# A change to a kernel

A Trainium2 kernel in raw Bass. Each change is traced through the code before it is run; then its result is given, and at the end why.

## The inputs

From the reference program:

~~~python
kernel_name = 'mk_xattn_ffn_d2_seqx_r8_d02bc0'
~~~

The reference program's inputs, by name, type and shape:

~~~text
x: float32 [64, 64, 256]
ctx_2048: float32 [64, 64, 256]
L0_xattn_Wq: float32 [64, 64]
L0_xattn_bq: float32 [64]
L0_xattn_Wk: float32 [64, 64]
L0_xattn_bk: float32 [64]
L0_xattn_Wv: float32 [64, 64]
L0_xattn_bv: float32 [64]
L0_xattn_Wo: float32 [64, 64]
L0_xattn_bo: float32 [64]
L0_ffn_W_router: float32 [256, 64]
L0_ffn_W_gate: float32 [64, 256, 96]
L0_ffn_W_up: float32 [64, 256, 96]
L0_ffn_W_down: float32 [64, 96, 256]
L1_xattn_Wq: float32 [64, 64]
L1_xattn_bq: float32 [64]
L1_xattn_Wk: float32 [64, 64]
L1_xattn_bk: float32 [64]
L1_xattn_Wv: float32 [64, 64]
L1_xattn_bv: float32 [64]
L1_ffn_router_weight: float32 [256, 64]
L1_ffn_gate_proj: float32 [64, 256, 96]
L1_ffn_up_proj: float32 [64, 256, 96]
L1_ffn_down_proj: float32 [64, 96, 256]
~~~

## The kernel

This version passes the check below. Parts that the changes do not touch are left out, as marked.

~~~python
from contextlib import ExitStack
import numpy as np
import concourse.bass as bass
from concourse import mybir
F32 = mybir.dt.float32
BF16 = mybir.dt.bfloat16
I32 = mybir.dt.int32
U32 = mybir.dt.uint32
ALU = mybir.AluOpType
ACT = mybir.ActivationFunctionType
AX = mybir.AxisListType
P = 128
B, C, T = 64, 64, 256
NH, HC = 8, 8
PAIRS = B // 2
TOKENS = B * C
E, I, K = 64, 96, 8
CAP = 2 * (512 * K) // E
TILES0 = TOKENS * K // P + E
UNITS = 16
GROUPS = 4
SLOTS = 8
SLOTS_Q = ((0, 0, 1, 3), (1, 3, 1, 2), (2, 5, 1, 1))
SLOTS_K = ((0, 1, 2, 3), (1, 0, 4, 2), (2, 2, 1, 1))
MAXROW = 6 * HC
SCALE = float(HC) ** -0.5
EPS = 1e-5
STRIDE = TOKENS
DISPATCH = E * STRIDE
LAST = STRIDE - P
CLEARS = E
CLEAR_AT = 4
CHOSEN = float(1 << 19)
ULP = 23 - 19
WIDTH = 2 * 2 * I + T
EARLY = 12
SOON, LATER = 10, 8
FIRST = EARLY + SOON + LATER
AHEAD = 9
LAG = dict(load=0, comb=1, front=2, stack=3, smax=4, attn=5, back=6, route=7, place=8, post=9)
STEPS = PAIRS + LAG["post"]
FB = 8
PACK = 4
BITS = 6
ZERO_ODD = 64
ODD_EVERY = 7
NB = 3
PACE = ((6, 8, 10, 12, 14, 0, 2, 4), (2, 3, 4, 5, 6, 7, 8, 9))
AT_ONCE = 5
FULL = 6
PRODUCTS = (0, 1, 2, 3)
ADDED, TWO, ONE, ALL, MOMENTS = (4, 5, 7, 8), 6, 7, 9, (10, 11)
def units_of_products(s0):
    if s0 >= FULL:
        return PRODUCTS
    return (12, 13, 14, 15) if s0 == FULL - 2 else (8, 9, 10, 11)
def units_of_sum(s0):
    if s0 >= FULL:
        return ADDED, TWO, ONE, ALL, MOMENTS
    if s0 == FULL - 1:
        return (10, 11, 13, 14), 12, 13, 15, (15, 15)
    return (0,) * 4, 0, 0, 0, (0, 0)
AHEAD_OF_ROOTS = 5
MISC = {
    layer: [("mT1", "attn"), ("RK", "place"), ("V", "smax"), ("K", "front"), ("OT0", "back"), ("OT1", "back"),
            ("Q", "front"), ("NT", "back"), ("mT0", "smax"), ("XT", "route"), *last]
    for layer, last in enumerate(((("WO", "back"), ("LG", "route")), (("LG", "route"), ("LIST", "post"))))
}
class Step:
    def __init__(self, layer, s0, it=0):
        self.L, self.s0, self.it = layer, s0, it
    def on(self, stage):
        return 0 <= self.s0 - LAG[stage] < PAIRS
    def buf(self, stage):
        return (self.s0 - LAG[stage]) % NB
    def pair(self, stage):
        return self.s0 - LAG[stage] + self.it * 3
    def n(self, stage, per=1, extra=None):
        t0 = self.s0 - LAG[stage] + PAIRS * self.L
        extra = per if extra is None else extra
        return self.it * (3 * per) + (per * t0 + extra)
    def nbuf(self, stage, per=16):
        b = self.buf(stage)
        uses = len([t for t in range(PAIRS) if t % NB == b])
        t0 = self.s0 - LAG[stage]
        return self.it * per + per * (uses * self.L + t0 // NB + 1)
    def n1(self, stage, per=1, extra=None):
        extra = per if extra is None else extra
        return self.it * (3 * per) + (per * (self.s0 - LAG[stage]) + extra)
    def nbuf1(self, stage, per=16):
        return self.it * per + per * ((self.s0 - LAG[stage]) // NB + 1)
    def roots(self):
        return self.s0 - LAG["front"] + 1 + self.L * (STEPS - LAG["front"] - 2)
    def before(self, item):
        names = [name for name, _ in MISC[self.L]]
        i = names.index(item)
        bank, s = i % 2, self.s0
        while s >= 0:
            i -= 2
            if i < 0:
                i, s = i + len(names), s - 1
            if (self.L, s, names[i]) == (1, FULL - 2, "Q"):
                continue
            if 0 <= s - LAG[MISC[self.L][i][1]] < PAIRS and s >= 0:
                return bank, MISC[self.L][i], Step(self.L, s, self.it)
        return bank, None, None
def steps(layer, body):
    for s in range(STEPS):
        body(Step(layer, s))
def row(t, n=P):
    return bass.ds(t * n, n)
def build(nc, x, ctx, tables, wts, out):
    stack = ExitStack()
    with stack:
        def sb(name, shape, dt=F32):
            return stack.enter_context(nc.sbuf_tensor(name, shape, dt))
        def sem(name):
            return stack.enter_context(nc.semaphore(name))
        def sems(name, n=NB):
            return [sem(f"{name}{i}") for i in range(n)]
        def dram(name, shape, dt=F32):
            return nc.dram_tensor(name, shape, dt).ap()
        stack_d = [[dram(f"{n}_stack_d{b}", (SLOTS, P, T), BF16) for b in range(NB)] for n in "qk"]
        x1_d = dram("x1_d", (TOKENS, T))
        x2_d = dram("x2_d", (TOKENS, T))
        xs_d = dram("xs_d", (DISPATCH, T))
        xn_d = dram("xn_d", (TOKENS + P, T + E))
        odd_d = dram("odd_d", (TOKENS + P, T))
        y0_d = dram("y0_d", (TILES0 * P, T))
        psS = [stack.enter_context(nc.psum_tensor(f"psS{i}", [P, 512], F32)) for i in range(3)]
        psE = [stack.enter_context(nc.psum_tensor(f"psE{i}", [P, 512], F32)) for i in range(2)]
        psO = stack.enter_context(nc.psum_tensor("psO", [P, 512], F32))
        psM = [stack.enter_context(nc.psum_tensor(f"psM{i}", [P, 512], F32)) for i in range(2)]
        ident = sb("ident", [P, P])
        ones = sb("ones", [P, P], BF16)
        tri = sb("tri", [P, P], BF16)
        tri0 = sb("tri0", [P, P], BF16)
        iota_e = sb("iota_e", [P, E])
        iota_i = sb("iota_i", [P, P], I32)
        part1 = sb("part1", [P, 1])
        base0 = sb("base0", [P, E])
        one_row = sb("one_row", [P, T], BF16)
        tally = [sb(f"tally{i}", [P, 2, E]) for i in range(2)]
        total = tally[1][:, 1, :]
        id_acc = sb("id_acc", [P, E])
        power = sb("power", [P, 2])
        part_i = sb("part_i", [P, 1], I32)
        slot_i = sb("slot_i", [P, 3], I32)
        base_i = sb("base_i", [P, E], I32)
        slotk = sb("slotk", [P, 3])
        row_all = sb("row_all", [P, PAIRS * K], I32)
        guard = sb("guard", [1, 1], I32)
        guard_f = sb("guard_f", [P, 4, E])
        top_all = sb("top_all", [P, PAIRS * K])
        w_all = sb("w_all", [P, PAIRS * K])
        idx_e = sb("idx_e", [P, E], I32)
        wbd1 = {n: sb(f"proj_{n}1", [P, P]) for n in "qkv"}
        bias = sb("bias", [P, 9])
        bias_c = sb("bias_c", [P, 9])
        wr = [sb(f"router{L}", [P, 2, E]) for L in range(2)]
        mv = sb("mv", [P, 2, 2])
        cnt = sb("cnt", [P, 8, E])
        cnti = sb("cnti", [P, E], I32)
        cumT = sb("cumT", [E, P])
        tri_f = sb("tri_f", [E, E])
        cmp_ = sb("cmp_", [P, 3, E])
        cmpm = sb("cmpm", [P, 3, E])
        owner = sb("owner", [P, 4, 3])
        tabrow = sb("tabrow", [1, TILES0], I32)
        tabpack = sb("tabpack", [1, TILES0 // PACK], I32)
        tab_e = sb("tab_e", [1, TILES0 // PACK, PACK])
        tab_p = sb("tab_p", [1, TILES0 // PACK])
        att = ExitStack()
        def ab(name, shape, dt=F32):
            return att.enter_context(nc.sbuf_tensor(name, shape, dt))
        cos = ab("cos", [P, T])
        sin = ab("sin", [P, T])
        wbd = [{n: ab(f"proj_{n}0", [P, P]) for n in "qrksvo"}, wbd1]
        wcmp = ab("wcmp", [P, 9, C])
        xin = [ab(f"xin{b}", [P, T]) for b in range(NB)]
        x2 = [ab(f"x2_{b}", [P, T]) for b in range(NB)]
        ctx_t = [ab(f"ctx{b}", [P, T]) for b in range(NB)]
        xres = [ab(f"xres{b}", [P, T]) for b in range(NB)]
        xn = [ab(f"xn{b}", [P, T]) for b in range(NB)]
        pad = ab("pad", [P, 2, T], BF16)
        rope = ab("rope", [P, 2, 2, T])
        qk = [ab(f"qk{b}", [P, 2, T]) for b in range(NB)]
        rem = ab("rem", [P, 2, T])
        parts = [ab(f"parts{b}", [P, 2, 3, T], BF16) for b in range(NB)]
        mx = [ab(f"mx{b}", [P, 2, 16]) for b in range(NB)]
        mhi = [ab(f"mhi{h}", [16, P], BF16) for h in range(2)]
        mlo = [ab(f"mlo{h}", [16, P], BF16) for h in range(2)]
        v = [ab(f"v{b}", [P, 2, UNITS, 32]) for b in range(NB)]
        osb = ab("osb", [P, GROUPS, T])
        rec = ab("rec", [P, 2, UNITS])
        nrm = ab("nrm", [P, 2, P])
        nt = ab("nt", [P, T])
        x1 = [ab(f"x1_{b}", [P, T]) for b in range(NB)]
        stats = ab("stats", [P, 2, 6])
        ve = ab("ve", [P, 2])
        below = ab("below", [P, 2])
        rstd = ab("rstd", [P, 2, 2])
        xr = [ab(f"xr{b}", [P, T + E]) for b in range(NB)]
        xT = ab("xT", [P, 2, P])
        logit = ab("logit", [P, E])
        rest = ab("rest", [P, E])
        top = [ab(f"top{b}", [P, 8]) for b in range(NB)]
        topi = [ab(f"topi{b}", [P, 8], U32) for b in range(NB)]
        mask = [ab(f"mask{b}", [P, E], BF16) for b in range(NB)]
        ntop = ab("ntop", [P, 1])
        ex = ab("ex", [P, E])
        exm = ab("exm", [P, E])
        den = ab("den", [P, 2])
        chosen = [ab(f"chosen{b}", [P, K]) for b in range(NB)]
        ranks = ab("ranks", [P, 2, K], I32)
        fields = ab("fields", [P, 2, K], I32)
        rank_at = ab("rank_at", [P, P], BF16)
        expert_at = ab("expert_at", [P, E])
        hotr = ab("hotr", [P, K, P], BF16)
        hote = ab("hote", [P, 2, K, E], BF16)
        yg = ab("yg", [P, K, T])
        ys = ab("ys", [P, K, T])
        zf = xr[0]
        below_these = nc.sbuf_bytes_remaining
        q2 = [ab(f"q2_{b}", [P, 8, T], BF16) for b in range(NB)]
        k2 = [ab(f"k2_{b}", [P, 8, 2 * T], BF16) for b in range(NB)]
        prob = [ab(f"prob{g}", [P, 4, 512]) for g in range(3)]
        assert nc.sbuf_bytes_remaining >= 4 * EARLY * WIDTH and below_these >= 4 * FIRST * WIDTH
        att.close()
        ffn = ExitStack()
        def fb(name, shape, dt=F32):
            return ffn.enter_context(nc.sbuf_tensor(name, shape, dt))
        xg = [fb(f"xg{b}", [P, T + E]) for b in range(FB)]
        idx = [fb(f"idx{b}", [P, 1], I32) for b in range(FB)]
        xgT = [fb(f"xgT{b}", [P, 2, P]) for b in range(2)]
        sil = [fb(f"sil{b}", [P, I]) for b in range(2)]
        hid = [fb(f"hid{b}", [P, I]) for b in range(2)]
        hT = [fb(f"hT{b}", [I, P]) for b in range(2)]
        y_all = fb("y_all", [P, FB, T])
        y = [y_all[:, b, :] for b in range(FB)]
        idx_s = [fb(f"idx_s{b}", [P, 1], I32) for b in range(FB)]
        wcol = [fb(f"wcol{b}", [P, 1]) for b in range(FB)]
        match = fb("match", [P, K, K])
        fhot = fb("fhot", [P, K, E])
        rowd = fb("rowd", [P, PAIRS * K])
        expert_i = fb("expert_i", [P, PAIRS * K], I32)
        expert = fb("expert", [P, PAIRS * K])
        spare = (nc.sbuf_bytes_remaining - 4 * E * WIDTH) // 4
        if spare > 0:
            fb("spare", [P, spare])
        wt = fb("wt", [P, E, WIDTH])
        ffn.close()
        s_bar = sem("s_bar")
        s_pool_set, s_vec_set = sem("s_pool_set"), sem("s_vec_set")
        s_clear, s_pad = sem("s_clear"), sem("s_pad")
        d_small, d_setup, d_table = sem("d_small"), sem("d_setup"), sem("d_table")
        d_x, d_ctx, d_xres = sems("d_x"), sems("d_ctx"), sems("d_xres")
        d_parts, d_stack = sems("d_parts"), sems("d_stack")
        d_max = [sems("d_maxa"), sems("d_maxb")]
        d_x2, d_x1, d_xn, d_sent = sems("d_x2"), sems("d_x1"), sems("d_xn"), sems("d_sent")
        d_yg = sems("d_yg", 2)
        s_guard = sem("s_guard")
        s_comb = sem("s_comb")
        s_mvx, s_mvr, s_rstd = sem("s_mvx"), sem("s_mvr"), sem("s_rstd")
        s_xn, s_xr = sem("s_xn"), sem("s_xr")
        s_qp, s_kp, s_qr, s_kr, s_qk = (sem(n) for n in ("s_qp", "s_kp", "s_qr", "s_kr", "s_qk"))
        s_p1, s_rem, s_p2, s_p3 = (sem(n) for n in ("s_p1", "s_rem", "s_p2", "s_p3"))
        s_score, s_max = sem("s_score"), sem("s_max")
        s_mhi, s_mT, s_mlo = sems("s_mhi", 2), sems("s_mT", 2), sems("s_mlo", 2)
        s_st, s_exp = sem("s_st"), sem("s_exp")
        s_pv, s_oev = sem("s_pv"), sem("s_oev")
        s_vp, s_v = sem("s_vp"), sem("s_v")
        s_ot, s_nrm = sems("s_ot", 2), sems("s_nrm", 2)
        s_ntp, s_nt, s_wo, s_x1 = (sem(n) for n in ("s_ntp", "s_nt", "s_wo", "s_x1"))
        s_xtp, s_xT, s_lgp, s_logit = (sem(n) for n in ("s_xtp", "s_xT", "s_lgp", "s_logit"))
        s_top, s_ntop, s_mask, s_rkp = (sem(n) for n in ("s_top", "s_ntop", "s_mask", "s_rkp"))
        s_tot, s_ex, s_chosen, s_wk, s_wall = (
# ... lines 278 to 291 left out
        block = stack.enter_context(nc.Block())
        def barrier(eng, k):
            eng.drain().then_inc(s_bar, 1)
            eng.wait_ge(s_bar, 5 * k)
        def wait(eng, semaphore, value):
            if not isinstance(value, int) or value > 0:
                eng.wait_ge(semaphore, value)
        def hold(eng, semaphore, value):
            wait(eng, semaphore, value)
        def uses_of(b):
            return len([t for t in range(PAIRS) if t % NB == b])
        def last(st, stage, per=1, back=1):
            return st.n(stage, per, per * (1 - back))
        def lastbuf(st, stage, per=16):
            return st.nbuf(stage, per) - per
        FREE = dict(mT0=s_mlo[0], mT1=s_mlo[1], V=s_v, OT0=s_nrm[0], OT1=s_nrm[1], Q=s_qr, K=s_kr,
                    NT=s_nt, WO=s_x1, XT=s_xT, LG=s_logit, RK=s_tot, LIST=s_list)
        def bank(pe, st, item):
            at, before, then = st.before(item)
            if before:
                name, stage = before
                if name == "LIST":
                    pe.wait_ge(s_list, then.n1(stage))
                elif name == "NT" and st.L == 1:
                    pe.wait_ge(s_x1, then.n(stage))
                else:
                    pe.wait_ge(FREE[name], then.n(stage))
            return psM[at]
        def over_k(tile):
            return tile[:, :].unsqueeze(1).broadcast_to((P, K, tile.shape[1]))
        def over_e(tile, n=E):
            return tile.unsqueeze(2).broadcast_to((P, K, n))
        def head_cols(tile, o, n):
            return tile[:, :].rearrange("p (h r) -> p h r", r=32)[:, :, o:o + n]
        def item_bank(L, name):
            return [n for n, _ in MISC[L]].index(name) % 2
        FLAG = dict(idx=0, gather=4, X=8, GU=9, H=10, D=11)
        JOBS = (TILES0, E)
        class Slot:
            def __init__(self, layer, s0, it=0):
                self.L, self.s0, self.it = layer, s0, it
            def on(self, stage):
                return 0 <= self.s0 - FLAG[stage] < JOBS[self.L]
            def job(self, stage):
                return self.s0 - FLAG[stage] + self.it * FB
            def pair_job(self, stage):
                return (self.s0 - FLAG[stage]) // 2 + self.it * (FB // 2)
            def buf(self, stage, n=FB):
                return (self.s0 - FLAG[stage]) % n
            def n(self, stage, back=0):
                return self.it * FB + (self.s0 - FLAG[stage] + 1 - back + (JOBS[0] if self.L else 0))
            def nbuf0(self, stage, back=0):
                return self.it * 16 + 16 * ((self.s0 - FLAG[stage]) // FB + 1 - back)
        def slots(layer, body, look_up=None, before=None, aside=None, table=None):
            end = JOBS[layer] + FLAG["D"]
            table = {} if table is None else table
            for s in range(end):
                if look_up and s % FB == 0:
                    look_up(table, s)
                if before and s % FB == 0 and 0 < s <= E:
                    before(s // FB - 1)
                body(Slot(layer, s), table)
                if aside and s // FB < PAIRS:
                    aside(s // FB, s % FB)
        def first_rows(table, s):
            lo, hi = len(table), min(s + 2 * FB - FLAG["gather"], TILES0)
            if lo < hi:
                _, values = nc.values_load_multi_w_load_instructions(
                    tabrow[0:1, lo:hi], engines=(mybir.EngineType.SP,), min_val=0, max_val=DISPATCH - P,
                    skip_runtime_bounds_check_because="the table is clamped")
                table.update(zip(range(lo, hi), values))
        def experts(table, s):
            lo, hi = len(table), min(s + 2 * FB, TILES0)
            if lo < hi:
                _, words = nc.values_load_multi_w_load_instructions(
                    tabpack[0:1, lo // PACK:hi // PACK], engines=(mybir.EngineType.PE,),
                    min_val=0, max_val=(1 << PACK * BITS) - 1,
                    skip_runtime_bounds_check_because="four experts of six bits")
                for n in range(lo, hi):
                    table[n] = (words[(n - lo) // PACK] >> (n % PACK * BITS)) & (E - 1)
        def load_weights(eng, layer, e):
            at = E - 1 - e
            eng.dma_start(wt[:, at, 0:4 * I], wts["gu"][layer][:, e, :]).then_inc(d_w[e // FB], 16)
            eng.dma_start(wt[0:I, at, 4 * I:WIDTH], wts["dn"][layer][:, e, :]).then_inc(d_w[e // FB], 16)
        def load_soon(sp, first, n):
            sp.wait_ge(s_max, UNITS * PAIRS)
            sp.wait_ge(s_exp, UNITS * PAIRS)
            sp.wait_ge(s_pv, 4 * PAIRS)
            for e in range(first, first + n):
                load_weights(sp, 0, e)
        def clear_end(eng, engine):
            eng.wait_ge(s_guard, 1)
            eng.wait_ge(d_zero, 16 * CLEARS)
            _, ends = nc.values_load_multi_w_load_instructions(
                guard[0:1, 0:1], engines=(engine,), min_val=0, max_val=DISPATCH - P,
                skip_runtime_bounds_check_because="the row is clamped")
            eng.dma_start(xs_d[bass.ds(ends[0], P), :], xn_d[TOKENS:TOKENS + P, 0:T]).then_inc(d_small, 16)
# ... lines 389 to 404 left out
        def by_channel(eng, dst, src):
            for c in range(HC):
                part = src.rearrange("(j c r) t -> c j r t", j=2, r=8)[c]
                eng.dma_start(dst[2 * HC * c:2 * HC * (c + 1), :], part).then_inc(d_table, 16)
        @block.sync
        def _(sp):
# ... lines 411 to 415 left out
            def load_x(st):
                b, t = st.buf("load"), st.pair("load")
                hold(sp, s_xn, last(st, "load", back=NB))
                sp.dma_start(xin[b][:, :], (x, x1_d)[st.L][row(t), :]).then_inc(d_x[b], 16)
            def load_ctx(st):
                b, t = st.buf("comb"), st.pair("comb")
                hold(sp, s_vp, last(st, "comb", back=NB))
                sp.dma_start(ctx_t[b][:, :], ctx[row(t), :]).then_inc(d_ctx[b], 16)
            load_x(Step(0, LAG["load"]))
            load_ctx(Step(0, LAG["comb"]))
            by_channel(sp, cos, tables[0])
            barrier(sp, 1)
            zeros = xn_d[TOKENS:TOKENS + P, 0:T]
            def set_up():
                sp.wait_ge(s_pad, 2)
                for b in range(NB):
                    sp.dma_start(stack_d[0][b][6:8, :, :].rearrange("s p t -> p s t"),
                                 pad[:, 1:2, :].broadcast_to((P, 2, T))).then_inc(d_setup, 16)
                    sp.dma_start(stack_d[1][b][6:8, :, :].rearrange("s p t -> p s t"),
                                 pad[:, :, :]).then_inc(d_setup, 16)
                sp.wait_ge(s_pool_set, 1)
                sp.dma_start(xn_d[TOKENS:TOKENS + P, :], zf[:, :]).then_inc(d_setup, 16)
                sp.dma_start(out[TOKENS:TOKENS + P, :], zf[:, 0:T]).then_inc(d_setup, 16)
            def body(st):
                L = st.L
                first = L == 0 and st.s0 == 0
                if st.on("load") and not first:
                    load_x(st)
                if first:
                    set_up()
                if st.on("attn"):
                    b, t = st.buf("attn"), st.pair("attn")
                    hold(sp, s_x1, last(st, "attn", back=NB))
                    if L == 1:
                        hold(sp, d_x2[b], st.nbuf1("attn"))
                    sp.dma_start(xres[b][:, :], (x, x2_d)[L][row(t), :]).then_inc(d_xres[b], 16)
                if st.on("post") and L == 1:
                    b, t = st.buf("post"), st.pair("post")
                    hold(sp, s_wall, st.n1("post"))
                    sp.dma_start(xn_d[row(t), :], xr[b][:, :]).then_inc(d_xn[b], 16)
                if st.on("stack"):
                    b = st.buf("stack")
                    hold(sp, s_p3, st.n("stack"))
                    hold(sp, d_stack[b], lastbuf(st, "stack", 16 * 4))
                    for i, slots_of in enumerate((SLOTS_Q, SLOTS_K)):
                        for part, first, step, n in slots_of:
                            to = stack_d[i][b][first, :, :]
                            sp.dma_start(bass.AP(to.tensor, to.offset, [[T, P], [step * P * T, n], [1, T]]),
                                         parts[b][:, i, part:part + 1, :].broadcast_to((P, n, T)))\
                              .then_inc(d_parts[b], 16)
                if st.on("attn"):
                    b = st.buf("attn")
                    for i, (part, made) in enumerate(((mhi[1], s_mhi[1]), (mlo[1], s_mlo[1]))):
                        sp.wait_ge(made, st.n("attn"))
                        sp.dma_start(q2[b][MAXROW + i:MAXROW + i + 65:64, 4:8, :].rearrange("p g t -> p (g t)"),
                                     part[:, :]).then_inc(d_max[1][b], 16)
                if st.on("comb") and (L == 1 or st.s0 > LAG["comb"]):
                    load_ctx(st)
                if st.on("stack"):
                    b = st.buf("stack")
                    hold(sp, s_st, last(st, "stack", UNITS, back=NB))
                    hold(sp, d_parts[b], st.nbuf("stack", 16 * 6))
                    if st.s0 == LAG["stack"]:
                        if L == 0:
                            sp.wait_ge(d_setup, 16 * (2 + 2 * NB))
                        else:
                            sp.wait_ge(s_clear, 2)
                    for hh in range(2):
                        for i, dst in enumerate((q2[b][64 * hh:64 * hh + 64, :, :],
                                                 k2[b][64 * hh:64 * hh + 64, :, hh * T:(hh + 1) * T])):
                            row0 = stack_d[i][b][0, HC * hh, :]
                            sp.dma_start(dst, bass.AP(row0.tensor, row0.offset,
                                                      [[2 * HC * T, SLOTS * HC], [T, 8], [1, T]]))\
                              .then_inc(d_stack[b], 16)
                summed = Step(1, st.s0 - 1)
                if L == 1 and summed.on("comb"):
                    b, t = summed.buf("comb"), summed.pair("comb")
                    hold(sp, s_x2, summed.n1("comb"))
                    sp.dma_start(x2_d[row(t), :], x2[b][:, :]).then_inc(d_x2[b], 16)
                if L == 0 and 0 <= st.s0 - CLEAR_AT < PAIRS:
                    for e in (2 * (st.s0 - CLEAR_AT), 2 * (st.s0 - CLEAR_AT) + 1):
                        sp.dma_start(xs_d[bass.ds(e * STRIDE + LAST, P), :], zeros).then_inc(d_zero, 16)
                if st.on("smax"):
                    b = st.buf("smax")
                    for i, (part, made) in enumerate(((mhi[0], s_mhi[0]), (mlo[0], s_mlo[0]))):
                        sp.wait_ge(made, st.n("smax"))
                        sp.dma_start(q2[b][MAXROW + i:MAXROW + i + 65:64, 0:4, :].rearrange("p g t -> p (g t)"),
                                     part[:, :]).then_inc(d_max[0][b], 16)
                if st.on("back"):
                    b, t = st.buf("back"), st.pair("back")
                    hold(sp, s_x1, st.n("back"))
                    sp.dma_start((x1_d, out)[L][row(t), :], x1[b][:, :]).then_inc(d_x1[b], 16)
                if L == 0 and st.s0 == LAG["back"] + PAIRS - 1:
                    load_soon(sp, EARLY, SOON)
            for L in range(2):
                steps(L, body)
                if L == 0:
                    load_soon(sp, EARLY + SOON, LATER)
                for b in range(NB):
                    sp.wait_ge(d_x1[b], 16 * (L + 1) * uses_of(b))
                    if L == 1:
                        sp.wait_ge(d_xn[b], 16 * uses_of(b))
                if L == 0:
                    clear_end(sp, mybir.EngineType.SP)
                    sp.wait_ge(s_r3, 2)
                    table = {}
                    first_rows(table, 0)
                barrier(sp, 2 + 2 * L)
                if L == 0:
                    slots(L, sp_slot, first_rows, table=table)
                    for b in range(FB):
                        sp.wait_ge(d_y[b], 16 * TILES0 // FB)
                barrier(sp, 3 + 2 * L)
        @block.gpsimd
        def _(pool):
            g = nc.gpsimd
            g.memset(ident[:, :], 0.0)
            g.memset(zf[:, :], 0.0)
            g.memset(one_row[:, :], 1.0)
            g.memset(power[:, :], -0.5)
            g.iota(iota_i[:, :], [[1, P]], base=0, channel_multiplier=0)
            pool.drain().then_inc(s_pool_set, 1)
            pool.wait_ge(s_pool_set, 1)
            g.affine_select(out=ident[:, :], in_=ident[:, :], compare_op=ALU.not_equal, fill=1.0,
                            base=0, pattern=[[-1, P]], channel_multiplier=1)
            g.affine_select(out=tri[:, :], in_=one_row[:, 0:P], compare_op=ALU.is_gt, fill=0.0,
                            base=0, pattern=[[1, P]], channel_multiplier=-1)
            g.iota(part_i[:, 0:1], [[0, 1]], base=0, channel_multiplier=1)
            g.iota(slot_i[:, :], [[P, 3]], base=0, channel_multiplier=1)
            g.iota(base_i[:, :], [[STRIDE, E]], base=0, channel_multiplier=0)
            pool.drain().then_inc(s_pool_set, 1)
            for b in range(NB):
                g.memset(k2[b][:, :, :].bitcast(F32), 0.0)
            barrier(pool, 1)
            def body(st):
                L = st.L
                def paced(unit):
                    if st.on("attn"):
                        hold(pool, s_exp, st.n("attn", UNITS, unit + 1))
                def scatter(k, unit):
                    stage = "place" if k < AT_ONCE else "post"
                    if not st.on(stage):
                        return
                    b = st.buf(stage)
                    if k == 0:
                        hold(pool, s_posi, st.n1(stage))
                        if st.s0 == LAG[stage] + PAIRS - 1:
                            pool.wait_ge(d_zero, 16 * CLEARS)
                    paced(unit)
                    g.indirect_dma_start(xs_d[:, :], bass.IndirectOffsetOnAxis(row_all[:, row(st.pair(stage) * K + k, 1)], 0),
                                         xr[b][:, 0:T], None).then_inc(d_sent[b], 16)
                def gather(st, k, unit):
                    if not st.on("load"):
                        return
                    if st.s0 > LAG["load"]:
                        if k < 4:
                            hold(pool, s_comb, st.n1("load", 4, k + 1 - 4))
                        else:
                            hold(pool, s_sum, st.n1("load", 4, k - 3 - 4))
                    if st.on("attn"):
                        paced(unit)
                    g.indirect_dma_start(yg[:, k, :], None, y0_d[:, :],
                                         bass.IndirectOffsetOnAxis(row_all[:, row(st.pair("load") * K + k, 1)], 0))\
                     .then_inc(d_yg[k // 4], 16)
                def roots():
                    if not (st.on("front") or st.on("route")):
                        return
                    if st.on("front"):
                        pool.wait_ge(s_mvx, st.n("front"))
                    if st.on("route"):
                        pool.wait_ge(s_mvr, st.n("route"))
                    done = 4 * (st.roots() - 1)
                    wait(pool, s_rstd, done)
                    g.tensor_scalar(ve[:, :], mv[:, :, 1], EPS, None, ALU.add).then_inc(s_rstd, 1)
                    g.tensor_scalar(below[:, :], mv[:, :, 0], -1.0, None, ALU.mult).then_inc(s_rstd, 1)
                    pool.wait_ge(s_rstd, done + 2)
                    g.tensor_tensor(rstd[:, 0, :], ve[:, :], power[:, :], ALU.pow).then_inc(s_rstd, 1)
                    pool.wait_ge(s_rstd, done + 3)
                    g.tensor_tensor(rstd[:, 1, :], below[:, :], rstd[:, 0, :], ALU.mult).then_inc(s_rstd, 1)
                def rotated():
                    if not st.on("front"):
                        return
                    b = st.buf("front")
                    hold(pool, s_qr, st.n("front"))
                    hold(pool, s_kr, st.n("front"))
                    g.tensor_tensor(qk[b][:, :, :], rope[:, 0, :, :], rope[:, 1, :, :], ALU.add).then_inc(s_qk, 1)
                def remainder():
                    if not st.on("front"):
                        return
                    b = st.buf("front")
                    if L == 0:
                        hold(pool, s_qk, st.n("front"))
                    hold(pool, s_p1, st.n("front"))
                    if L == 1:
                        hold(pool, s_qr, st.n("front"))
                    hold(pool, s_p3, last(st, "front"))
                    g.tensor_tensor(rem[:, :, :], qk[b][:, :, :], parts[b][:, :, 0, :], ALU.subtract).then_inc(s_rem, 1)
                def third_part():
                    if not st.on("front"):
                        return
                    b = st.buf("front")
                    hold(pool, s_p2, st.n("front"))
                    hold(pool, s_rem, st.n("front"))
                    g.tensor_tensor(parts[b][:, :, 2, :], rem[:, :, :], parts[b][:, :, 1, :], ALU.subtract).then_inc(s_p3, 1)
                roots()
                if L == 0:
                    for k in (5, 6, 7):
                        scatter(k, PACE[L][k])
                    scatter(0, PACE[L][0])
                    rotated()
                    for k in (1, 2):
                        scatter(k, PACE[L][k])
                    remainder()
                    scatter(3, PACE[L][3])
                    third_part()
                    scatter(4, PACE[L][4])
                else:
                    if 0 < st.s0 < FULL:
                        for k in range(AHEAD_OF_ROOTS, K):
                            gather(Step(1, st.s0 - 1), k, 0)
                    if st.s0 >= FULL:
                        for k in range(K):
                            gather(st, k, PACE[L][k])
                    elif st.s0 == FULL - 1:
                        for k in range(4):
                            gather(st, k, 0)
                    remainder()
                    third_part()
                    if st.s0 < FULL - 1:
                        for k in range(AHEAD_OF_ROOTS):
                            gather(st, k, 0)
                    elif st.s0 == FULL - 1:
                        for k in range(4, K):
                            gather(st, k, 0)
            def slot_body(st, table):
                L = st.L
                if st.on("gather"):
                    b = st.buf("gather")
                    hold(pool, s_idx, st.n("gather") - JOBS[0])
                    hold(pool, s_xp, st.n("gather", FB))
                    hold(pool, s_wcol, st.n("gather", FB) - JOBS[0])
                    g.indirect_dma_start(xg[b][:, :], None, xn_d[:, :],
                                         bass.IndirectOffsetOnAxis(idx[b][:, 0:1], 0)).then_inc(d_xg[b], 16)
                if st.on("D"):
                    b = st.buf("D")
                    hold(pool, s_y, st.n("D"))
                    odd = st.buf("D", 2)
                    hold(pool, d_acc[odd], st.pair_job("D") * 16)
                    g.indirect_dma_start((out, odd_d)[odd][:, :], bass.IndirectOffsetOnAxis(idx_s[b][:, 0:1], 0),
                                         y[b], None, compute_op=ALU.add).then_inc(d_acc[odd], 16)
            for L in range(2):
                steps(L, body)
                if L == 0:
                    for b in range(NB):
                        pool.wait_ge(d_sent[b], 16 * K * uses_of(b))
                barrier(pool, 2 + 2 * L)
                if L == 1:
                    pool.wait_ge(d_zero, 16 * (CLEARS + PAIRS + 1))
                    pool.wait_ge(s_r2, 4)
                    slots(L, slot_body)
                    for odd in range(2):
                        pool.wait_ge(d_acc[odd], 16 * E // 2)
                    g.dma_start(out[0:TOKENS, :], odd_d[0:TOKENS, :], accum_op=ALU.add,
                                max_dma_last_dim=4096).then_inc(d_sum, 16)
                    pool.wait_ge(d_sum, 16)
                barrier(pool, 3 + 2 * L)
        @block.scalar
        def _(act):
            a = nc.scalar
            by_channel(act, sin, tables[1])
            by_channel(act, bias_c, wts["bias"])
            barrier(act, 1)
            def body(st):
                L = st.L
                def o_out(stage, q):
                    if not st.on(stage):
                        return
                    act.wait_ge(s_pv, st.n(stage, 4, q + 1))
                    if q == 0:
                        wait(act, s_ot[1], last(st, stage))
                    a.copy(osb[:, q, :], psO[:, (q % 2) * T:(q % 2 + 1) * T]).then_inc(s_oev, 1)
                def max_rows(stage, h):
                    act.wait_ge(s_mT[h], st.n(stage))
                    before = Step(L, st.s0 - 1, st.it)
                    if before.s0 >= LAG[stage]:
                        act.wait_ge(d_max[h][before.buf(stage)], before.nbuf(stage, 32))
                    a.copy(mhi[h][:, :], psM[item_bank(L, f"mT{h}")][0:16, 0:P]).then_inc(s_mhi[h], 1)
                filled = L == 1 and st.s0 == FULL - 2
                for u in range(UNITS):
                    if u == 15 and 0 <= st.s0 - AHEAD < EARLY // 2:
                        for e in (2 * (st.s0 - AHEAD), 2 * (st.s0 - AHEAD) + 1):
                            load_weights(act, L, e)
                    if st.on("attn"):
                        act.wait_ge(s_st, st.n("attn", UNITS, u + 1))
                        if u % 4 == 0:
                            wait(act, s_pv, st.n("attn", 4, u // 4 - 2))
                        gr = (4 * (st.s0 - LAG["attn"]) + u // 4) % 3
                        ring = u % 2
                        a.activation(prob[gr][:, u % 4, :], psE[ring][:, :], ACT.Exp, scale=SCALE).then_inc(s_exp, 1)
                    products = units_of_products(st.s0)
                    if L == 1 and u in products and st.on("comb"):
                        k = products.index(u)
                        if k == 0:
                            act.wait_ge(d_yg[0], st.n1("comb", 16 * 4))
                            wait(act, s_x2, st.n1("comb", 1, 0))
                        a.mul(ys[:, k, :], yg[:, k, :], w_all[:, bass.ds(st.pair("comb") * K + k, 1)]).then_inc(s_comb, 1)
                    if L == 1 and u in (15 if filled else 7, 5) and st.on("front"):
                        b, i = st.buf("front"), 1 if u == 5 else 0
                        act.wait_ge((s_qp, s_kp)[i], st.n("front"))
                        wait(act, s_rem, last(st, "front", back=NB))
                        ps = psE[0] if filled and i == 0 else psM[item_bank(1, "QK"[i])]
                        a.activation(qk[b][:, i, :], ps[:, 0:T], ACT.Identity,
                                     bias=bias_c[:, 5 + i:6 + i]).then_inc((s_qr, s_kr)[i], 1)
                    if L == 1 and u == 10 and st.on("post"):
                        act.wait_ge(s_eq, st.n1("post"))
                        a.mul(hote[:, 1, :, :], hote[:, 0, :, :], part1[:, 0:1]).then_inc(s_hote, 1)
                    if u == 0:
                        o_out("back", 2)
                    if u == 3:
                        o_out("back", 3)
                    if L == 0 and u == 8 and st.on("back"):
                        act.wait_ge(s_ntp, st.n("back"))
                        wait(act, s_wo, last(st, "back"))
                        a.activation(nt[:, :], psM[item_bank(0, "NT")][:, 0:T], ACT.Identity,
                                     bias=bias[:, 7:8]).then_inc(s_nt, 1)
                    if u == 8:
                        o_out("attn", 0)
                    if u == 12:
                        o_out("attn", 1)
                    if u == 1 and st.on("attn"):
                        max_rows("attn", 1)
                    if u == (10, 11)[L] and st.on("route"):
                        act.wait_ge(s_xtp, st.n("route"))
                        wait(act, s_lgp, last(st, "route"))
                        a.copy(xT[:, :, :].rearrange("p c t -> p (c t)"), psM[item_bank(L, "XT")][:, 0:2 * P]).then_inc(s_xT, 1)
                    if u == 9 and st.on("smax"):
                        max_rows("smax", 0)
                    if u == (14 if filled else 6) and (st.on("front") or st.on("route")):
                        act.wait_ge(s_rstd, 4 * st.roots())
                    if u == (14 if filled else 6) and st.on("front"):
                        b = st.buf("front")
                        wait(act, s_qp, last(st, "front", back=NB))
                        a.activation(xn[b][:, :], (xin, x2)[L][b][:, :], ACT.Identity, bias=rstd[:, 1, 0:1],
                                     scale=rstd[:, 0, 0:1]).then_inc(s_xn, 1)
                    if u == (6, 8)[L] and st.on("route"):
                        b = st.buf("route")
                        if L == 0:
                            wait(act, d_sent[b], lastbuf(st, "route", 16 * K))
                        else:
                            wait(act, d_xn[b], st.nbuf1("route") - 16)
                        a.activation(xr[b][:, 0:T], x1[b][:, :], ACT.Identity, bias=rstd[:, 1, 1:2],
                                     scale=rstd[:, 0, 1:2]).then_inc(s_xr, 1)
                    if u == 4 and st.on("smax"):
                        b = st.buf("smax")
                        act.wait_ge(s_vp, st.n("smax"))
                        if L == 1 and st.s0 == LAG["smax"]:
                            act.wait_ge(s_clear, 2)
                        wait(act, s_pv, last(st, "smax", 4, back=NB))
                        a.copy(v[b][:, :, :, 0:HC],
                               psM[item_bank(L, "V")][:, 0:2 * P].rearrange("p (s h c) -> p s h c", s=2, c=HC))\
                         .then_inc(s_v, 1)
                    if u == (15 if filled else (11, 9)[L]) and st.on("front"):
                        b = st.buf("front")
                        act.wait_ge(s_qk if L == 0 else s_qr, st.n("front"))
                        wait(act, d_parts[b], lastbuf(st, "front", 16 * 6))
                        a.copy(parts[b][:, :, 0, :], qk[b][:, :, :]).then_inc(s_p1, 1)
                    if u == 13 and st.on("route"):
                        act.wait_ge(s_lgp, st.n("route"))
                        wait(act, s_mask, last(st, "route"))
                        wait(act, s_ex, last(st, "route"))
                        a.copy(logit[:, :], psM[item_bank(L, "LG")][:, 0:E]).then_inc(s_logit, 1)
                    if u == (15 if filled else 13) and st.on("front"):
                        b = st.buf("front")
                        act.wait_ge(s_rem, st.n("front"))
                        a.copy(parts[b][:, :, 1, :], rem[:, :, :]).then_inc(s_p2, 1)
                    if u == 2 and st.on("place"):
                        b = st.buf("place")
                        if L == 1:
                            act.wait_ge(s_top, st.n("place"))
                            wait(act, s_ex, st.n("place", 1, 0))
                            a.mul(ntop[:, :], top[b][:, 0:1], -1.0).then_inc(s_ntop, 1)
                        act.wait_ge(s_ntop, st.n("place"))
                        wait(act, s_wk if L == 0 else s_wall, st.n1("place", 1, 0))
                        if L == 0:
                            a.activation(ex[:, 0:K], top[b][:, :], ACT.Exp, bias=ntop[:, 0:1]).then_inc(s_ex, 1)
                        else:
                            a.activation(ex[:, :], logit[:, :], ACT.Exp, bias=ntop[:, 0:1]).then_inc(s_ex, 1)
            def slot_body(st, table):
                for e in range((FIRST, EARLY)[st.L], E):
                    if st.s0 == (FLAG["X"] + (e - FIRST) * 3 // 2, e - EARLY)[st.L]:
                        load_weights(act, st.L, e)
                if st.on("X"):
                    act.wait_ge(s_xp, st.n("X"))
                    wait(act, s_gup, st.n("X", 2))
                    a.copy(xgT[st.buf("X", 2)][:, :, :].rearrange("p c t -> p (c t)"),
                           psS[st.buf("X", 2)][:, 0:2 * P]).then_inc(s_xgT, 1)
# ... lines 812 to 819 left out
            for L in range(2):
                steps(L, body)
                act.wait_ge((s_wk, s_wall)[L], PAIRS)
                a.activation(ex[:, 0:1], ex[:, 0:1], ACT.Silu)
                barrier(act, 2 + 2 * L)
                slots(L, slot_body)
                barrier(act, 3 + 2 * L)
        @block.vector
        def _(dve):
# ... lines 829 to 832 left out
                def add(self, ins, name=None):
                    ins.then_inc(s_chain, 1)
                    self.n += 1
                    self.marks[name] = self.n
                def join(self, name=None):
                    n = self.marks[name] if name else self.n
                    if isinstance(self.it, int):
                        dve.wait_ge(s_chain, n)
                    else:
                        hold(dve, s_chain, self.it * self.per + n)
# ... lines 843 to 882 left out
            for i, (L, n) in enumerate(place_of):
                for b in range(2):
# ... lines 885 to 890 left out
                    v_.tensor_copy(dst, src)
            barrier(dve, 1)
            def body(st):
                L, it = st.L, st.it
                def red(u):
                    b = st.buf("smax")
                    bg, tt = u // 2, u % 2
                    dve.wait_ge(s_score, st.n("smax", UNITS, u + 1))
                    v_.tensor_reduce(mx[b][:, bg // 4, :].rearrange("p (h r) -> p h r", h=2)[:, :, (bg % 4) * 2 + tt],
                                     psS[(UNITS * (st.s0 - LAG["smax"]) + u) % 3][:, :].rearrange("p (h s) -> p h s", h=2), AX.X, ALU.max, negate=True)\
                      .then_inc(s_max, 1)
                def split_max(stage, h):
                    dve.wait_ge(s_mhi[h], st.n(stage))
                    v_.tensor_tensor(mlo[h][:, :], psM[item_bank(L, f"mT{h}")][0:16, 0:P], mhi[h][:, :], ALU.subtract)\
                      .then_inc(s_mlo[h], 1)
                def invert(h):
                    ps = psM[item_bank(L, f"OT{h}")]
                    dve.wait_ge(s_ot[h], st.n("back"))
                    ch.add(v_.reciprocal(rec[:, h, :], head_cols(ps, 8, 1).rearrange("p h o -> p (h o)")), f"rec{h}")
                def normalise(h):
                    ps = psM[item_bank(L, f"OT{h}")]
                    wait(dve, s_ntp, last(st, "back"))
                    ch.join(f"rec{h}")
                    r = rec[:, h, :]
                    v_.tensor_tensor(nrm[:, h, :].rearrange("p (h c) -> p h c", c=HC), head_cols(ps, 0, HC),
                                     bass.AP(r.tensor, r.offset, [list(r.ap[0]), [1, UNITS], [0, HC]]),
                                     ALU.mult).then_inc(s_nrm[h], 1)
                def rotate(i):
                    b = st.buf("front")
                    ps = psM[item_bank(0, "QK"[i])]
                    dve.wait_ge((s_qp, s_kp)[i], st.n("front"))
                    wait(dve, s_qk, last(st, "front"))
                    v_.scalar_tensor_tensor(rope[:, 0, i, :], ps[:, 0:T], bias_c[:, 2 * i:2 * i + 1], cos[:, :],
                                            ALU.add, ALU.mult)
                    v_.scalar_tensor_tensor(rope[:, 1, i, :], ps[:, T:2 * T], bias_c[:, 2 * i + 1:2 * i + 2], sin[:, :],
                                            ALU.add, ALU.mult).then_inc((s_qr, s_kr)[i], 1)
                def add_row(st, k):
                    b = st.buf("comb")
                    if k == 4:
                        dve.wait_ge(d_yg[1], st.n1("comb", 16 * 4))
                        dve.wait_ge(d_x[b], st.nbuf("comb"))
                    else:
                        dve.wait_ge(s_sum, st.n1("comb", 4, k - 4))
                    v_.scalar_tensor_tensor(ys[:, 4, :], yg[:, k, :], w_all[:, bass.ds(st.pair("comb") * K + k, 1)],
                                            xin[b][:, :] if k == 4 else ys[:, 4, :], ALU.mult, ALU.add)\
                      .then_inc(s_sum, 1)
# ... lines 937 to 970 left out
                for u in range(UNITS):
# ... lines 972 to 1029 left out
                    if u == 9 and st.on("place"):
# ... lines 1031 to 1035 left out
                        else:
                            v_.tensor_scalar(xr[b][:, T:T + E], exm[:, :], den[:, 1:2], None, ALU.mult)\
                              .then_inc(s_wall, 1)
                    if L == 0 and u == 4 and st.on("front"):
# ... lines 1040 to 1109 left out
            def link(ins):
                ch.add(ins)
                ch.join()
# ... lines 1113 to 1187 left out
            def all_rows():
                dve.wait_ge(s_match, 6 * PAIRS)
                link(v_.tensor_copy(expert[:, :], row_all[:, :]))
                link(v_.tensor_tensor(rowd[:, :], rowd[:, :], expert[:, :], ALU.add))
                link(v_.tensor_copy(row_all[:, :], rowd[:, :]))
            def lists():
                link(v_.tensor_scalar(cnt[:, 0, :], id_acc[:, :], 0.0, None, ALU.is_equal))
                link(v_.tensor_scalar(cnt[:, 1, :], id_acc[:, :], -1.0, None, ALU.add))
                link(v_.tensor_scalar(cnt[:, 2, 0:1], part1[:, :], float(TOKENS), None, ALU.add))
                link(v_.scalar_tensor_tensor(cnt[:, 3, :], cnt[:, 0, :], cnt[:, 2, 0:1], cnt[:, 1, :],
                                             ALU.mult, ALU.add))
                v_.tensor_copy(idx_e[:, :], cnt[:, 3, :]).then_inc(s_r2, 1)
                dve.wait_ge(s_r2, 4)
            def slot_body(st, table):
                L = st.L
# ... lines 1203 to 1229 left out
            for L in range(2):
                steps(L, body)
                if L == 0:
                    clear_rows()
                    tiles_table()
                barrier(dve, 2 + 2 * L)
                if L == 0:
                    link(v_.tensor_scalar(expert_i[:, :], row_all[:, :], STRIDE.bit_length() - 1, None,
# ... lines 1238 to 1242 left out
                if L == 0:
                    all_rows()
                    link(v_.tensor_copy(total, base0[:, :]))
                barrier(dve, 3 + 2 * L)
        @block.tensor
        def _(pe):
            m_ = nc.tensor
            barrier(pe, 1)
            def body(st):
                L = st.L
                def scores(u):
                    b, bg, tt = st.buf("smax"), u // 2, u % 2
                    if u == 0:
                        pe.wait_ge(d_stack[b], st.nbuf("smax", 16 * 4))
                    wait(pe, s_max, st.n("smax", UNITS, u - 2))
                    m_.matmul(psS[(UNITS * (st.s0 - LAG["smax"]) + u) % 3][:, :], q2[b][:, bg, tt * P:(tt + 1) * P], k2[b][:, bg, :],
                              start=True, stop=True).then_inc(s_score, 1)
# ... lines 1260 to 1297 left out
                def q_rows(st):
                    b = st.buf("front")
                    product("Q", "front", [(s_xn, st.n("front"))],
                            [(wbd[L][n][:, :], xn[b][:, :]) for n in ("qr", "q")[L]], s_qp)
                for u in range(UNITS):
# ... lines 1303 to 1337 left out
                    if u == 10 and st.on("route"):
                        b = st.buf("route")
                        product("XT", "route", [(s_xr, st.n("route"))],
                                [(xr[b][:, i * P:(i + 1) * P], None) for i in range(2)], s_xtp)
                    if u == 12 and st.on("back") and L == 0:
                        product("WO", "back", [(s_nt, st.n("back"))], [(wbd[0]["o"][:, :], nt[:, :])], s_wo)
# ... lines 1344 to 1385 left out
            def weights_of(st, stage, table, rows, first, n):
                at = E - 1 - st.job(stage) if st.L == 1 else table[st.s0 - FLAG[stage]]
                return wt[0:rows, bass.ds(at, 1), first:first + n].rearrange("p o n -> p (o n)")
            for L in range(2):
                steps(L, body)
                if L == 0:
# ... lines 1392 to 1401 left out
                    pe.wait_ge(s_r3, 2)
                barrier(pe, 2 + 2 * L)
                def weights(group):
                    pe.wait_ge(d_w[group], 32 * FB * (L + 1))
                slots(L, slot_body, None if L else experts, weights)
                barrier(pe, 3 + 2 * L)
def rotary_tables():
    half = HC // 2
    inv = (np.float32(1.0) / np.float32(10000.0) ** (np.arange(0, HC, 2, dtype=np.float32) / np.float32(HC)))
    pos = np.arange(T, dtype=np.float32)[:, None] * inv.astype(np.float32)[None, :]
    c = np.cos(pos.astype(np.float64)).astype(np.float32).T
    s = np.sin(pos.astype(np.float64)).astype(np.float32).T
    cos = np.concatenate([c, c])
    sin = np.concatenate([-s, s])
    return tuple(np.ascontiguousarray(np.broadcast_to(a[None, :, None, :], (2, HC, 8, T)).reshape(P, T))
                 for a in (cos, sin))
def kernel(**inputs):
# ... lines 1419 to 1421 left out
    def stacked(w, roll=0):
        w = np.roll(w.reshape(4, 2, HC, -1), roll, axis=2)
        return w.transpose(3, 1, 2, 0).reshape(C, C)
    def stacked_bias(b, roll=0):
        b = np.roll(b.reshape(4, 2, HC), roll, axis=2).transpose(1, 2, 0)
        return np.repeat(b[:, :, None, :], 2, axis=2).reshape(P)
# ... lines 1428 to 1431 left out
    bias = np.stack([stacked_bias(a["L0_xattn_bq"]), stacked_bias(a["L0_xattn_bq"], 4),
                     stacked_bias(a["L0_xattn_bk"]), stacked_bias(a["L0_xattn_bk"], 4),
                     np.tile(a["L0_xattn_bo"], 2),
                     stacked_bias(a["L1_xattn_bq"]), stacked_bias(a["L1_xattn_bk"]),
                     np.tile(a["L0_xattn_bv"], 2), np.tile(a["L1_xattn_bv"], 2)], axis=1)
# ... lines 1437 to 1442 left out
    for L, (g, u, d) in enumerate((("L0_ffn_W_gate", "L0_ffn_W_up", "L0_ffn_W_down"),
                                   ("L1_ffn_gate_proj", "L1_ffn_up_proj", "L1_ffn_down_proj"))):
# ... lines 1445 to 1450 left out
    ap = {n[3:]: nc.dram_tensor(n, z.shape, mybir.dt.from_np(z.dtype), kind="ExternalInput").ap()
          for n, z in arrays.items()}
    out = nc.dram_tensor("out", (TOKENS + P, T), F32, kind="ExternalOutput").ap()
# ... lines 1454 to 1459 left out
~~~

## The check

Each version is built for the chip and then run in the instruction-level simulator with its race detector on. The run must end, and the outputs must be finite and agree with the reference within bounds. A version can fail by a data race, a semaphore race, a deadlock, NaN or inf, wrong values, a read of memory that it has not written, or a refusal by the build. The simulator fills memory that was never written with NaN and refuses most reads of bytes that still belong to an earlier tile. The race detector takes semaphore waits and drains, with what follows from them, as order. Queue order serves between TensorE's matmuls and transposes, except in the row-tile case below; on another engine it does not order a compute instruction's write after an earlier compute instruction's read, whatever the distance. It also counts as data races, when nothing orders them, two engines on one PSUM bank and 32-partition quadrant, reads included; two matmuls from different row tiles of one tiling mode into one bank and quadrant; and two Pool instructions in which different Q7 cores both read or both write the same 16 partitions, the cores being counted from each operand's start partition. A wait on an engine's compute instruction covers its earlier compute instructions. Most reads of SBUF or PSUM bytes last written under another tensor's name are refused, padding included.

## Change 1, to the kernel above

~~~diff
--- before.py
+++ after.py
@@ -563,7 +563,7 @@
                             pool.wait_ge(d_zero, 16 * CLEARS)
                     paced(unit)
                     g.indirect_dma_start(xs_d[:, :], bass.IndirectOffsetOnAxis(row_all[:, row(st.pair(stage) * K + k, 1)], 0),
-                                         xr[b][:, 0:T], None).then_inc(d_sent[b], 16)
+                                         xr[b][:, 0:T], None, bounds_check=E * CAP - 1, oob_is_err=False).then_inc(d_sent[b], 16)
                 def gather(st, k, unit):
                     if not st.on("load"):
                         return
~~~

### Trace

1. The diff has one hunk, in `scatter` of the Pool body. The indirect DMA that writes `xs_d` rows from `xr[b][:, 0:T]` gains `bounds_check=E * CAP - 1` and `oob_is_err=False`. It touches destination `xs_d`, index columns of `row_all`, source `xr[b]` and semaphore `d_sent[b]`. No shape, name or wait changes.

2. Constants. `CAP = 2 * (512 * K) // E` = 2·4096 // 64 = 128, so `E * CAP - 1` = 8191. `STRIDE = TOKENS` = 64·64 = 4096, and `DISPATCH = E * STRIDE` = 262144, which is the row count of `xs_d`. The last real row is 262143, so the new bound covers the first 8192 rows.

3. Is the index perhaps compact, of the form expert·CAP + rank? `g.iota(base_i[:, :], [[STRIDE, E]], base=0, channel_multiplier=0)` makes bases 0, 4096, 8192, ..., 258048. After layer 0, `expert_i` is taken from `row_all` with `STRIDE.bit_length() - 1` = 12 as the shift operand, so the expert sits above bit 12. The lines in `body` that write `row_all` are left out, but both printed uses give row = e·4096 + rank. The index is not compact.

4. Rows by expert. Expert 0 has rows 0..4095 and expert 1 rows 4096..8191; both are kept. Expert 2 starts at 8192 > 8191 and is dropped. Expert 31 starts at 126976 and expert 63 at 258048; both are dropped. With `oob_is_err=False` a dropped row raises no error and its write is skipped. Each token has K = 8 distinct experts, so at least six of its eight writes are lost: of 4096·8 = 32768 rows, at least 24576.

5. Trips of `scatter` in layer 0. For pair 0, k = 0..4 run at s0 = 8 (`place`) and k = 5..7 at s0 = 9 (`post`). Pair 16 runs at s0 = 24 and 25, pair 31 at 39 and 40. Every trip uses the same bound, so no pair escapes.

6. Could the semaphore starve? The end of layer 0 waits for `d_sent[b]` at `16 * K * uses_of(b)`: 11 uses for b = 0 give 1408. One instruction still carries one increment of 16. The Trainium skill's DMA page says each participating engine posts its +1 through its last descriptor, separate from the data. It does not say how a skipped row is treated, but nothing printed links the increment to the count of rows landed. A hang is not shown, and the existing `d_sent` waits keep their values.

7. Do other writers fill the dropped rows? `sp.dma_start(xs_d[bass.ds(e * STRIDE + LAST, P), :], zeros)` has LAST = 3968, so it fills rows e·4096 + 3968 to e·4096 + 4095 for 64 experts. For expert 2 that is 12160..12287; row 8192 is outside it. `clear_end` writes `xs_d[bass.ds(ends[0], P), :]`, 128 rows from a guard row on each engine that calls it. The clearing rows come from `clear_rows`, left out; its purpose is seen from `guard` and "the row is clamped". These are blocks behind an expert's count, not the token rows at the front. `xs_d` is an internal DRAM tensor that no printed line fills in full.

8. Who reads those rows? `first_rows` loads `tabrow` values in 0..DISPATCH − P on SP, after `s_r3`, and passes them to `sp_slot`. That function is left out, so its exact DMA is not seen. The table range is that of `xs_d` starts, `JOBS[0]` is TILES0 = 320, and layer 0 has no Pool gather: `slots` on Pool runs only for L == 1. The table therefore points SP at 128-row blocks of `xs_d`, including each used expert's first block. Tiles of experts 0 and 1 read written data; the first tile of a used expert 2 starts at 8192, where nobody wrote.

9. Could the table shrink with the drop? It is built from counts (`tally`, `total`, `cnt`, `owner`) and not from what reached DRAM, so the tiles for experts 2..63 remain. A silent skip therefore becomes a read of never-written DRAM, which the simulator holds as NaN. If that read is carried through, transposes, the gate matmul and `y0_d` would be NaN too, then the layer-1 `gather` and `ys`.

10. Race and legality. The destination AP, index column and source are the old ones, and fewer writes add no overlap. The queue remains Pool, which the skill requires for indirect DMA. The bound is a non-negative integer below the tensor's 262144 rows, so no build refusal is visible.

11. Weighing: the failure depends only on any token choosing an expert from 2 up, which top-8 routing of distinct experts guarantees. It is met in layer 0's tile loads as a read of unwritten `xs_d` rows. The same event may be reported as NaN, the next candidate; finite wrong values are less likely since nothing finite fills the rows. The forecast is an unwritten read.

Verdict before the run: it reads memory that it has not written, or goes out of bounds (chance of passing: 3 in 100).

### Result

The version produced NaN or inf.

~~~text
NonfiniteError: xs_d has 13568 nan elements, 41.40625%
~~~

## Trying a fix

Step 4 found it: rows above 8191 are skipped. The message's 13568 NaN elements are 53 rows of 256 columns in a 32768-element, 128-row block; likely a tile whose other 75 rows were written. The bound must admit every row up to 262143, while remaining a bound.

~~~diff
--- before.py
+++ after.py
@@ -564,5 +564,5 @@
                     paced(unit)
                     g.indirect_dma_start(xs_d[:, :], bass.IndirectOffsetOnAxis(row_all[:, row(st.pair(stage) * K + k, 1)], 0),
-                                         xr[b][:, 0:T], None, bounds_check=E * CAP - 1, oob_is_err=False).then_inc(d_sent[b], 16)
+                                         xr[b][:, 0:T], None, bounds_check=DISPATCH - 1, oob_is_err=False).then_inc(d_sent[b], 16)
                 def gather(st, k, unit):
                     if not st.on("load"):
~~~

`DISPATCH - 1` is 262143, the last row of `xs_d`, so every row of the form e·4096 + rank lands again and the bound still skips anything beyond the tensor. Waits, increments and space totals stay as they were. The remaining risk is a larger bound value being refused, or a second fault in the skipping mode that the NaN hid. The failing run already built with a bound, so both look unlikely. Chance of passing: 95 in 100.

The patched version passed the check.

The pass confirms that the bound's value was the fault, and that the bounded, non-erroring scatter works here once it admits all of `xs_d`; the patched version was not run on a chip. The patch cures the fault and adds no order. It gives up the limit of `E * CAP` rows, and no run showed a row being skipped at the new bound. The origin of the 75 written rows is a guess at left-out lines.

## Why change 1 failed

The deciding rule comes from the code: a bound on an indirect scatter must cover the rows of the layout in use, expert·`STRIDE` + rank over `DISPATCH` rows, and not those of a compact layout with `CAP` rows per expert. Before the change these lines had no bound, so every row was written.

On a chip (not run), skipped rows would leave whatever HBM held, and six or more of each token's eight expert inputs would be lost, so the result would be harmed.

The trace in hindsight. The mechanism was right, but step 11's "The forecast is an unwritten read" missed how it is reported: the check raised `NonfiniteError`, which that step ranked next. Steps 2 to 4 decided it and hold. Step 3 rested partly on left-out writers of `row_all`, step 7 on `clear_rows`, step 8 on `sp_slot`, and step 9 on `tiles_table`.

Step 8's tile that starts at 8192 "where nobody wrote" goes further than the message, which names no row and shows part of the reported block finite. Those rows likely came from a clear; the zeroed rows from `LAST` lie just before the next expert's first row, so a tile that reaches back over them would fit.

The result settles that skipped rows stay NaN. It also suggests that the failing run got past the doubt of step 6 about `d_sent`, if the reader is a layer-0 tile load. The pass of the patched version leaves open which block was read first.

To carry over. When an indirect scatter gains a bound with errors turned off, compare the bound with the largest row the index layout can produce, here expert·`STRIDE` + rank. Then ask who writes the skipped rows before they are read.
